# Layer-1 ReLU of the first two batch tiles shared between ScalarE and VectorE, with the matching TensorE waits

A Trainium2 kernel in raw Bass, reviewed for correctness before it was run.

## The reference

~~~python
import numpy as np
import jax
import jax.numpy as jnp
def _softmax(x, axis=-1):
    return jax.nn.softmax(x, axis=axis)
def _gelu(x):
    return jax.nn.gelu(x, approximate=True)
def _silu(x):
    return jax.nn.silu(x)
def _sigmoid(x):
    return jax.nn.sigmoid(x)
def _layernorm(x, axis=-1, eps=1e-05):
    m = jnp.mean(x, axis=axis, keepdims=True)
    v = jnp.var(x, axis=axis, keepdims=True)
    return (x - m) / jnp.sqrt(v + eps)
def _scatter_add(tgt, idx, src, axis=0):
    return tgt.at[idx].add(src)
def _segment_sum(src, seg, n):
    return jax.ops.segment_sum(src, seg, n)
kernel_name = 'mk_dlrm_tower_d1_rec_r8_766735'
def setup_inputs(seed: int=0):
    np.random.seed(seed)
    _w = jnp.asarray
    def _rec_inputs():
        import jax
        import jax.numpy as jnp
        _tk = jax.random.key(seed)
        ids = jnp.stack([jax.random.randint(jax.random.fold_in(_tk, 200 + f), (512,), 0, v, jnp.int32) for f, v in enumerate([12500, 125000, 1250, 12500, 1000, 1000, 1000, 12500, 12500, 1250, 12500, 1250, 1000, 1250, 1250, 1250, 1000, 12500, 1250, 12500, 12500, 1250, 1250, 1000, 1250, 1250])], axis=1)
        tbl_0 = 0.05 * jax.random.normal(jax.random.fold_in(_tk, 500 + 0), (12500, 128), jnp.float32)
        tbl_1 = 0.05 * jax.random.normal(jax.random.fold_in(_tk, 500 + 1), (125000, 128), jnp.float32)
        tbl_2 = 0.05 * jax.random.normal(jax.random.fold_in(_tk, 500 + 2), (1250, 128), jnp.float32)
        tbl_3 = 0.05 * jax.random.normal(jax.random.fold_in(_tk, 500 + 3), (12500, 128), jnp.float32)
        tbl_4 = 0.05 * jax.random.normal(jax.random.fold_in(_tk, 500 + 4), (1000, 128), jnp.float32)
        tbl_5 = 0.05 * jax.random.normal(jax.random.fold_in(_tk, 500 + 5), (1000, 128), jnp.float32)
        tbl_6 = 0.05 * jax.random.normal(jax.random.fold_in(_tk, 500 + 6), (1000, 128), jnp.float32)
        tbl_7 = 0.05 * jax.random.normal(jax.random.fold_in(_tk, 500 + 7), (12500, 128), jnp.float32)
        tbl_8 = 0.05 * jax.random.normal(jax.random.fold_in(_tk, 500 + 8), (12500, 128), jnp.float32)
        tbl_9 = 0.05 * jax.random.normal(jax.random.fold_in(_tk, 500 + 9), (1250, 128), jnp.float32)
        tbl_10 = 0.05 * jax.random.normal(jax.random.fold_in(_tk, 500 + 10), (12500, 128), jnp.float32)
        tbl_11 = 0.05 * jax.random.normal(jax.random.fold_in(_tk, 500 + 11), (1250, 128), jnp.float32)
        tbl_12 = 0.05 * jax.random.normal(jax.random.fold_in(_tk, 500 + 12), (1000, 128), jnp.float32)
        tbl_13 = 0.05 * jax.random.normal(jax.random.fold_in(_tk, 500 + 13), (1250, 128), jnp.float32)
        tbl_14 = 0.05 * jax.random.normal(jax.random.fold_in(_tk, 500 + 14), (1250, 128), jnp.float32)
        tbl_15 = 0.05 * jax.random.normal(jax.random.fold_in(_tk, 500 + 15), (1250, 128), jnp.float32)
        tbl_16 = 0.05 * jax.random.normal(jax.random.fold_in(_tk, 500 + 16), (1000, 128), jnp.float32)
        tbl_17 = 0.05 * jax.random.normal(jax.random.fold_in(_tk, 500 + 17), (12500, 128), jnp.float32)
        tbl_18 = 0.05 * jax.random.normal(jax.random.fold_in(_tk, 500 + 18), (1250, 128), jnp.float32)
        tbl_19 = 0.05 * jax.random.normal(jax.random.fold_in(_tk, 500 + 19), (12500, 128), jnp.float32)
        tbl_20 = 0.05 * jax.random.normal(jax.random.fold_in(_tk, 500 + 20), (12500, 128), jnp.float32)
        tbl_21 = 0.05 * jax.random.normal(jax.random.fold_in(_tk, 500 + 21), (1250, 128), jnp.float32)
        tbl_22 = 0.05 * jax.random.normal(jax.random.fold_in(_tk, 500 + 22), (1250, 128), jnp.float32)
        tbl_23 = 0.05 * jax.random.normal(jax.random.fold_in(_tk, 500 + 23), (1000, 128), jnp.float32)
        tbl_24 = 0.05 * jax.random.normal(jax.random.fold_in(_tk, 500 + 24), (1250, 128), jnp.float32)
        tbl_25 = 0.05 * jax.random.normal(jax.random.fold_in(_tk, 500 + 25), (1250, 128), jnp.float32)
        _rk = jax.random.fold_in(_tk, 7)
        r_dense = -0.000520686 + 1.00062 * jax.random.normal(jax.random.fold_in(_rk, 101), (512, 128), jnp.float32)
        W_top1 = 0.0456912 * jax.random.normal(jax.random.fold_in(_tk, 801), (479, 512), jnp.float32)
        W_top2 = 0.0441942 * jax.random.normal(jax.random.fold_in(_tk, 802), (512, 256), jnp.float32)
        W_top3 = 0.0625 * jax.random.normal(jax.random.fold_in(_tk, 803), (256, 1), jnp.float32)
        b_top1 = jnp.zeros((512,), jnp.float32)
        b_top2 = jnp.zeros((256,), jnp.float32)
        return (r_dense, ids, tbl_0, tbl_1, tbl_2, tbl_3, tbl_4, tbl_5, tbl_6, tbl_7, tbl_8, tbl_9, tbl_10, tbl_11, tbl_12, tbl_13, tbl_14, tbl_15, tbl_16, tbl_17, tbl_18, tbl_19, tbl_20, tbl_21, tbl_22, tbl_23, tbl_24, tbl_25, W_top1, b_top1, W_top2, b_top2, W_top3)
    r_dense, ids, tbl_0, tbl_1, tbl_2, tbl_3, tbl_4, tbl_5, tbl_6, tbl_7, tbl_8, tbl_9, tbl_10, tbl_11, tbl_12, tbl_13, tbl_14, tbl_15, tbl_16, tbl_17, tbl_18, tbl_19, tbl_20, tbl_21, tbl_22, tbl_23, tbl_24, tbl_25, W_top1, b_top1, W_top2, b_top2, W_top3 = _rec_inputs()
    def _L0_rec_setup():
        import jax, jax.numpy as jnp
        import numpy as np
        B, NUM_EMBS, D = (2048, 26, 128)
        key = jax.random.key(seed)
        k1, k2 = jax.random.split(key)
        dense = jax.random.normal(k1, (B, D), dtype=jnp.float32)
        embs = jax.random.normal(k2, (B, NUM_EMBS, D), dtype=jnp.float32)
        return {'dense': dense, 'embs': embs}
    _L0_rec_all = _L0_rec_setup()
    _L0_rec_in = {k: v for k, v in _L0_rec_all.items() if k in ()}
    del _L0_rec_all
    return {'r_dense': r_dense, 'ids': ids, 'tbl_0': tbl_0, 'tbl_1': tbl_1, 'tbl_2': tbl_2, 'tbl_3': tbl_3, 'tbl_4': tbl_4, 'tbl_5': tbl_5, 'tbl_6': tbl_6, 'tbl_7': tbl_7, 'tbl_8': tbl_8, 'tbl_9': tbl_9, 'tbl_10': tbl_10, 'tbl_11': tbl_11, 'tbl_12': tbl_12, 'tbl_13': tbl_13, 'tbl_14': tbl_14, 'tbl_15': tbl_15, 'tbl_16': tbl_16, 'tbl_17': tbl_17, 'tbl_18': tbl_18, 'tbl_19': tbl_19, 'tbl_20': tbl_20, 'tbl_21': tbl_21, 'tbl_22': tbl_22, 'tbl_23': tbl_23, 'tbl_24': tbl_24, 'tbl_25': tbl_25, 'W_top1': W_top1, 'b_top1': b_top1, 'W_top2': W_top2, 'b_top2': b_top2, 'W_top3': W_top3}
def reference(r_dense, ids, tbl_0, tbl_1, tbl_2, tbl_3, tbl_4, tbl_5, tbl_6, tbl_7, tbl_8, tbl_9, tbl_10, tbl_11, tbl_12, tbl_13, tbl_14, tbl_15, tbl_16, tbl_17, tbl_18, tbl_19, tbl_20, tbl_21, tbl_22, tbl_23, tbl_24, tbl_25, W_top1, b_top1, W_top2, b_top2, W_top3):
    import jax
    import jax.numpy as jnp
    def _L0_rec_ref(dense, embs):
        import jax, jax.numpy as jnp
        import numpy as np
        B, NUM_EMBS, D = (2048, 26, 128)
        T = jnp.concatenate([dense[:, None, :], embs], axis=1)
        N = T.shape[1]
        Z = jnp.einsum('bnd,bmd->bnm', T, T)
        iu0, iu1 = jnp.triu_indices(N, k=1)
        return Z[:, iu0, iu1]
    e = jnp.stack([tbl_0[ids[:, 0]], tbl_1[ids[:, 1]], tbl_2[ids[:, 2]], tbl_3[ids[:, 3]], tbl_4[ids[:, 4]], tbl_5[ids[:, 5]], tbl_6[ids[:, 6]], tbl_7[ids[:, 7]], tbl_8[ids[:, 8]], tbl_9[ids[:, 9]], tbl_10[ids[:, 10]], tbl_11[ids[:, 11]], tbl_12[ids[:, 12]], tbl_13[ids[:, 13]], tbl_14[ids[:, 14]], tbl_15[ids[:, 15]], tbl_16[ids[:, 16]], tbl_17[ids[:, 17]], tbl_18[ids[:, 18]], tbl_19[ids[:, 19]], tbl_20[ids[:, 20]], tbl_21[ids[:, 21]], tbl_22[ids[:, 22]], tbl_23[ids[:, 23]], tbl_24[ids[:, 24]], tbl_25[ids[:, 25]]], axis=1)
    z = _L0_rec_ref(r_dense, e)
    z = z.reshape(z.shape[0], -1)
    h = jnp.concatenate([z, r_dense], axis=1)
    h = jnp.maximum(h @ W_top1 + b_top1, 0.0)
    h = jnp.maximum(h @ W_top2 + b_top2, 0.0)
    y = h @ W_top3
    return y
_drawn_inputs = setup_inputs
def setup_inputs(seed=0):
    import zlib
    import numpy as np
    out = dict(_drawn_inputs(seed))
    spreads = {'b_top1': (0.0, 0.1), 'b_top2': (0.0, 0.1)}
    factors = {}
    for name, (base, spread) in spreads.items():
        noise = np.random.default_rng([zlib.crc32(name.encode()), seed]).standard_normal(out[name].shape)
        drawn = base * np.exp(spread * noise) if base else spread * noise
        out[name] = jnp.asarray(drawn.astype(out[name].dtype))
    for name, factor in factors.items():
        out[name] = (out[name] * factor).astype(out[name].dtype)
    return out
~~~

## The kernel before

This version passed the check below.

~~~python
from contextlib import ExitStack
import concourse.bass as bass
from concourse import mybir
P = 128
BATCH = 512
TILES = BATCH // P
D = 128
SIZES = [12500, 125000, 1250, 12500, 1000, 1000, 1000, 12500, 12500, 1250, 12500, 1250, 1000, 1250, 1250, 1250, 1000,
         12500, 1250, 12500, 12500, 1250, 1250, 1000, 1250, 1250]
FIELDS = len(SIZES)
PLACES = FIELDS + 1
PAD = 32
SAMPLES = 4
H1 = 512
H2 = 256
ONEHOT = [4, 5, 6, 12, 16, 23, 2, 9, 11, 13, 14, 15, 18, 21]
K_OH = len(ONEHOT)
OH_ROWS = P
OH_CHUNKS = [-(-SIZES[f] // OH_ROWS) for f in ONEHOT]
KINDS = sorted(set(OH_CHUNKS))
MOST = max(OH_CHUNKS)
TABLES = 5
VECTOR_ROWS = [(3, 0)]
IDS = 6
HEADED = 1
HEAD = 4
PARTS = 3
HOTS = 8
LONE = 2
GROUP = 4
CHUNKS_PER_ROW = 3
CHUNKS_BEHIND = 14
GATHER_AFTER = {44: ("gram", 5)}
ACT_TABLES = [0, 1, 3, 5, 6, 7, 8, 9, 10, 11, 12, 13]
DENSE_AFTER = 5
COPIED_AFTER = 8
ROWS_AFTER = {4: [(0, 0)], 5: [(0, 1)], 6: [(0, 2)], 7: [(1, 0)], 8: [(1, 1)], 9: [(1, 2)], 10: [(2, 0)], 11: [(2, 1)],
              12: [(2, 2)]}
GATHERED = [f for f in range(FIELDS) if f not in ONEHOT]
PLACE_FIELDS = ONEHOT + GATHERED
FIRST = 1 + K_OH
ROW_TILES = TILES
LOOKUP_BANKS = 6
GROUPS = [(a, min(4, PLACES - a)) for a in range(FIRST, PLACES, 4)]
CHUNKS = 3
QUADS = P // PAD
LOW = FIELDS - QUADS * CHUNKS
SMALL = LOW - QUADS * CHUNKS
HIGH_ROWS = [LOW + CHUNKS * (g + 1) for g in range(QUADS)]
LOW_ROWS = [LOW - CHUNKS * g for g in range(QUADS)]
LOW_AT = [PAD - n for n in LOW_ROWS]
SMALL_AT = [PAD * (QUADS - SMALL + n) + HIGH_ROWS[QUADS - SMALL + n] for n in range(SMALL)]
MOVES = QUADS + SMALL
POOL_MOVES = 3
SHARED_MOVES = 3
PIECES = H2 // P
BLOCKS = H1 // P
BIAS_AT = PAD + HIGH_ROWS[1]
HALVES = 2
COUPLE = 2
COUPLED = PAD + FIELDS
GRAM_BANKS = 4
BANKS = 8
IN_TP = 3
LATE_HIGH = [0, TILES - 1]
HOMES = [0, 1, IN_TP, 0, 1, 0, 1, 0]
BANK = 512
QH = P // SAMPLES // HALVES
ACT_SAMPLES = 2
WARM_UP = 19
LOW_PARTS = {(i, 4 if OH_CHUNKS[i] == 8 else 6): (i + 1, 0, OH_CHUNKS[i + 1]) for i in range(K_OH - 1)}
LOW_PARTS.pop((0, 4))
LOW_PARTS.update({(0, 0): (0, 0, HEAD), (0, 6): (0, HEAD, OH_CHUNKS[0]), (1, 4): (1, 0, OH_CHUNKS[1]),
                  (1, 6): (2, 0, OH_CHUNKS[2])})
def timeline():
    steps = []
    for i in range(K_OH):
        steps.append(("onehot", 0, i))
        steps += [("rows", t, g) for t, g in ROWS_AFTER.get(i, [])]
    steps += [("rows", 3, 0), ("burst", 0, 0), ("gram", 0, 0), ("burst", 0, 1), ("gram", 0, 1), ("burst", 1, 0),
              ("gram", 1, 0), ("burst", 1, 1), ("gram", 1, 1), ("dense", 0, 0), ("burst", 2, 0), ("gram", 2, 0),
              ("layer1", 0, 0), ("layer1", 0, 1), ("rows", 3, 1), ("dense", 1, 0), ("layer2", 0, 0), ("rows", 3, 2),
              ("burst", 2, 1), ("gram", 2, 1), ("layer1", 1, 0), ("layer1", 1, 1), ("burst", 3, 0), ("gram", 3, 0),
              ("dense", 2, 0), ("layer2", 1, 0), ("burst", 3, 1), ("gram", 3, 1), ("layer1", 2, 0), ("layer1", 2, 1),
              ("dense", 3, 0), ("layer2", 2, 0), ("layer1", 3, 0), ("layer2", 3, 0), ("turn", 0, 0), ("layer3", 3, 0)]
    return steps
STEPS = timeline()
def banks_filled(step):
    return sum(kind == "rows" for kind, _, _ in STEPS[:STEPS.index(step) + 1])
def halves_before(n):
    return max([m + 1 for m in range(n) if HOMES[m] == HOMES[n]], default=0)
def rows_copied(n, vector):
    made = [(t, g) for kind, t, g in STEPS if kind == "rows"][:n]
    return sum((step in VECTOR_ROWS) == vector for step in made)
def first_hot(i):
    return sum(OH_CHUNKS[:i])
def ends_group(k):
    return k % GROUP == GROUP - 1 or k + 1 in [first_hot(i + 1) for i in range(K_OH)]
def groups_used(n):
    return sum(ends_group(k) for k in range(n - 1)) + 1
def chunks_first(j):
    return min(j * CHUNKS_PER_ROW - CHUNKS_BEHIND, first_hot(K_OH))
def split_parts(i, c):
    return i + min(i, HEADED) + (1 if i >= HEADED or c < HEAD else 2)
def by_both(t, u):
    return t == TILES - 1 and u % 2 == 1
def units_ready(t, u):
    if by_both(t, u):
        return u // 2 + 1
    return t + 1 + (u // 2 if t == TILES - 1 else 0)
def pair_of(i):
    return i - i % 2
def field_of(i, c):
    return pair_of(i) + c % 2
def row_chunk(i, c):
    return i % 2 * OH_CHUNKS[i] // 2 + c // 2
def looked_up(f):
    return first_hot(pair_of(f) + 2)
def ids_slot(f):
    return f % IDS
TABLE_OF = [i for i in range(K_OH) for _ in range(OH_CHUNKS[i])]
HOT_FIRST = [k for k in range(len(TABLE_OF)) if k < LONE or k % 2 == 0]
def hot_width(m):
    return 1 if HOT_FIRST[m] < LONE else 2
def by_scalar(m):
    i = TABLE_OF[HOT_FIRST[m]]
    return i in ACT_TABLES and HOT_FIRST[m] + 2 == first_hot(i + 1)
def hots_made(m, scalar):
    return sum(by_scalar(x) == scalar for x in range(m + 1))
def dlrm_tower(nc, dense, ids, ids_oh, tbls, small, w1, w2, tail, ends, out):
    f32, f32r, i32 = mybir.dt.float32, mybir.dt.float32r, mybir.dt.int32
    ALU, ACT = mybir.AluOpType, mybir.ActivationFunctionType
    with ExitStack() as ctx:
        def sb(name, shape, dt=f32):
            return ctx.enter_context(nc.sbuf_tensor(name, shape, dt))
        def pb(name, shape):
            return ctx.enter_context(nc.psum_tensor(name, shape, f32))
        def sem(name):
            return ctx.enter_context(nc.semaphore(name))
        idx = sb("idx", [P, TILES, len(GATHERED)], i32)
        dense_t = sb("dense_t", [D, BATCH])
        rows = sb("rows", [P, ROW_TILES, len(GATHERED), D])
        XT = sb("XT", [P, BATCH, PAD])
        Zt = sb("Zt", [P, TILES, CHUNKS, P])
        w1_sb = sb("w1_sb", [P, CHUNKS + 1, H1])
        w2_sb = sb("w2_sb", [P, BLOCKS, H2])
        tail_sb = sb("tail_sb", [P, 2, PIECES])
        ident = sb("ident", [P, P])
        ends_sb = sb("ends_sb", [P, 2, H2])
        y_column = sb("y_column", [P, TILES - 1])
        y = sb("y", [1, P])
        y_rows = sb("y_rows", [TILES - 1, P])
        ids_bc = sb("ids_bc", [OH_ROWS, IDS, BATCH], i32)
        rownum_i = sb("rownum_i", [OH_ROWS, len(KINDS), MOST], i32)
        rownum = sb("rownum", [OH_ROWS, len(KINDS), MOST])
        minus_row = sb("minus_row", [OH_ROWS, len(KINDS), MOST])
        table = sb("table", [OH_ROWS, TABLES, MOST * D])
        t_hi = sb("t_hi", [OH_ROWS, PARTS, MOST * D], f32r)
        t_lo = sb("t_lo", [OH_ROWS, PARTS, MOST * D], f32r)
        hot = sb("hot", [OH_ROWS, HOTS, BATCH], f32r)
        apart = sb("apart", [OH_ROWS, 2, 2 * BATCH])
        Zlow = table.rearrange("p t w -> p (t w)")[0:LOW, 0:2 * LOW * P].rearrange("p (t n b) -> p t n b", t=2, n=LOW)
        past_low = table.rearrange("p t w -> p (t w)")[:, 2 * LOW * P:2 * LOW * P + 2 * H2]
        h2 = past_low[:, 0:H2].rearrange("p (v b) -> p v b", v=PIECES)
        h2_sum_sb = past_low[:, H2:2 * H2]
        h1 = apart[:, :, 0:H1].rearrange("p t (u b) -> p t u b", b=P)
        banks_all = pb("banks_all", [P, BANKS, BANK])
        tp = banks_all[:, LOOKUP_BANKS:BANKS, :]
        work = banks_all[:, 0:LOOKUP_BANKS, :]
        gr = banks_all.rearrange("p (h k) (q n) -> p h (k q) n", k=HALVES, n=COUPLE * PAD)
        l2 = work[:, GRAM_BANKS, :]
        l1 = work[:, GRAM_BANKS + 1, :].rearrange("p (u b) -> p u b", b=P)
        idx_in, dense_in, w1_in, w2_in = sem("idx_in"), sem("dense_in"), sem("w1_in"), sem("w2_in")
        ids_in = [sem(f"ids_in{i}") for i in range(K_OH)]
        tail_in = [sem(f"tail_in{i}") for i in range(HEADED)]
        table_in = [sem(f"table_in{i}") for i in range(K_OH)]
        rows_in = [[sem(f"rows_in{t}_{g}") for g in range(len(GROUPS))] for t in range(TILES)]
        low_in = [sem(f"low_in{t}") for t in range(TILES)]
        tail_in_last, ends_in = sem("tail_in_last"), sem("ends_in")
        low_in_pool, y_out = [sem(f"low_in_pool{t}") for t in range(TILES)], sem("y_out")
        ident_zero, ident_ready, xt_ready, zt_ready = (
            sem("ident_zero"), sem("ident_ready"), sem("xt_ready"), sem("zt_ready"))
        iota_ready, rownum_ready = sem("iota_ready"), sem("rownum_ready")
        hi_ready, lo_ready, apart_ready = sem("hi_ready"), sem("lo_ready"), sem("apart_ready")
        hot_dve, hot_act, hot_used = sem("hot_dve"), sem("hot_act"), sem("hot_used")
        lookup_copied, last_copied, dense_copied = sem("lookup_copied"), sem("last_copied"), sem("dense_copied")
        lookup_dve = sem("lookup_dve")
        tp_full, tp_act, tp_dve = sem("tp_full"), sem("tp_act"), sem("tp_dve")
        gram_full, gram_dve, gram_act = sem("gram_full"), sem("gram_dve"), sem("gram_act")
        burst_done = sem("burst_done")
        low_dve, low_act = sem("low_dve"), sem("low_act")
        l1_part, l1_full, h1_ready, l2_full = sem("l1_part"), sem("l1_full"), sem("h1_ready"), sem("l2_full")
        h1_act, h2_act = sem("h1_act"), sem("h2_act")
        h2_sum, h2_ready, l3_full, y_ready = sem("h2_sum"), sem("h2_ready"), sem("l3_full"), sem("y_ready")
        turn_full, rows_ready, last_ready = sem("turn_full"), sem("rows_ready"), sem("last_ready")
        def lookup_bank(i):
            return work[:, (i - K_OH + GRAM_BANKS) % LOOKUP_BANKS, :]
        def l1_block(t, u):
            if t < TILES - 1:
                return l1[:, u, :]
            if u < COUPLE:
                return tp[:, u, 0:P]
            return work[:, u, 0:P]
        def l2_block(t, v):
            if t < TILES - 1:
                return l2[:, 0:H2] if t < TILES - 2 else work[:, GRAM_BANKS + 1, 0:H2]
            return work[:, 1 - v, 0:P]
        l3 = tp[0:1, 0, P:2 * P]
        y_turned = tp[0:TILES - 1, 1, P:2 * P]
        block = ctx.enter_context(nc.Block())
        def low_stars(queue, t, quadrants, moved):
            queue.wait_ge(low_dve, HALVES * (t + 1))
            queue.wait_ge(low_act, HALVES * (t + 1))
            queue.wait_ge(zt_ready, 1)
            for g in quadrants:
                n = LOW_ROWS[g]
                queue.dma_start(Zt[PAD * g + LOW_AT[g]:PAD * (g + 1), t, :, :].rearrange("n c b -> n (c b)"),
                                Zlow[0:n, t % 2, n - CHUNKS:n, :].rearrange("n c b -> n (c b)")).then_inc(moved, 16)
        @block.sync
        def _(sp):
            def table_ids(i):
                if i >= IDS:
                    sp.wait_ge(hot_used, groups_used(first_hot(i - IDS + 2)))
                sp.dma_start(ids_bc[:, ids_slot(i):ids_slot(i) + 2, :],
                             ids_oh[i:i + 2, :, :].rearrange("f p b -> p f b")).then_inc(ids_in[i], 16)
            sp.dma_start(idx[:], ids.rearrange("p (t f) -> p t f", t=TILES)).then_inc(idx_in, 16)
            for f in range(LONE):
                sp.dma_start(ids_bc[:, f, :], ids_oh[f, :, :]).then_inc(ids_in[f], 16)
            for i in range(K_OH):
                n = OH_CHUNKS[i]
                if i >= TABLES:
                    sp.wait_ge(lo_ready, split_parts(i - TABLES, MOST))
                for part, (c0, c1) in enumerate([(0, HEAD), (HEAD, n)] if i < HEADED else [(0, n)]):
                    if i == 0 and part == 0:
                        continue
                    sp.dma_start(table[:, i % TABLES, c0 * D:c1 * D],
                                 small[i][:, c0 * D:c1 * D]).then_inc(table_in[i] if part == 0 else tail_in[i], 16)
                if i > 0 and pair_of(i) == i:
                    table_ids(i)
                if i == DENSE_AFTER:
                    sp.dma_start(dense_t[:], dense).then_inc(dense_in, 16)
            sp.dma_start(w1_sb[:], w1).then_inc(w1_in, 16)
            sp.dma_start(w2_sb[:], w2.rearrange("(j p) k -> p j k", p=P)).then_inc(w2_in, 16)
            sp.dma_start(tail_sb[:], tail).then_inc(tail_in_last, 16)
            sp.dma_start(ends_sb[:], ends.broadcast_to((P, 2 * H2)).rearrange("p (e k) -> p e k", e=2)).then_inc(ends_in, 16)
            for t in range(TILES):
                low_stars(sp, t, range(QUADS - (SHARED_MOVES if t == TILES - 1 else POOL_MOVES)), low_in[t])
                for n, at in enumerate(SMALL_AT):
                    sp.dma_start(Zt[at:at + 1, t, n:SMALL, :],
                                 Zlow[n:n + 1, t % 2, n:SMALL, :]).then_inc(low_in[t], 16)
            sp.wait_ge(rows_ready, 1)
            sp.dma_start(out[0:(TILES - 1) * P, :].rearrange("(t p) o -> t (p o)", t=TILES - 1), y_rows[:]).then_inc(y_out, 16)
            sp.wait_ge(last_ready, 1)
            sp.dma_start(out[(TILES - 1) * P:BATCH, :].rearrange("p o -> o p"), y[:]).then_inc(y_out, 16)
            sp.wait_ge(y_out, 16 * 2)
        @block.gpsimd
        def _(pool):
            nc.gpsimd.memset(ident[:], 0.0).then_inc(ident_zero, 1)
            for v, n in enumerate(KINDS):
                nc.gpsimd.iota(rownum_i[:, v, :], pattern=[[1, MOST]], base=0,
                               channel_multiplier=n).then_inc(iota_ready, 1)
            pool.wait_ge(ident_zero, 1)
            nc.gpsimd.affine_select(out=ident[:], in_=ident[:], compare_op=ALU.not_equal, fill=1.0, base=0,
                                    pattern=[[-1, P]], channel_multiplier=1).then_inc(ident_ready, 1)
            nc.gpsimd.memset(Zt[:], 1.0).then_inc(zt_ready, 1)
            def row_turn(j):
                if 0 < chunks_first(j) and chunks_first(j - 1) < first_hot(K_OH):
                    pool.wait_ge(hot_used, groups_used(chunks_first(j)))
                if j in GATHER_AFTER:
                    kind, n = GATHER_AFTER[j]
                    if kind == "burst":
                        pool.wait_ge(burst_done, n)
                    else:
                        pool.wait_ge(gram_full, n)
            pool.wait_ge(idx_in, 16)
            for t in range(TILES):
                for g, (a, n) in enumerate(GROUPS):
                    for place in range(a, a + n):
                        f = PLACE_FIELDS[place - 1]
                        if (t, g, place) == (TILES - 1, len(GROUPS) - 1, a):
                            for early in range(2):
                                low_stars(nc.gpsimd, early, range(QUADS - POOL_MOVES, QUADS), low_in_pool[early])
                        row_turn(t * len(GATHERED) + place - FIRST)
                        nc.gpsimd.indirect_dma_start(
                            rows[:, t, place - FIRST, :], None, tbls[f],
                            bass.IndirectOffsetOnAxis(ap=idx[:, t, place - FIRST:place - FIRST + 1], axis=0)).then_inc(rows_in[t][g], 16)
            low_stars(nc.gpsimd, TILES - 2, range(QUADS - POOL_MOVES, QUADS), low_in_pool[TILES - 2])
            low_stars(nc.gpsimd, TILES - 1, range(QUADS - SHARED_MOVES, QUADS), low_in_pool[TILES - 1])
        @block.tensor
        def _(pe):
            banks, halves = 0, 0
            def from_dense(t, u):
                nc.tensor.matmul(l1_block(t, u), w1_sb[:, CHUNKS, u * P:(u + 1) * P], dense_t[:, t * P:(t + 1) * P],
                                 start=t == TILES - 1 or u == 0, stop=False)
            def from_pairs(t, u):
                for c in range(CHUNKS):
                    last = nc.tensor.matmul(l1_block(t, u), w1_sb[:, c, u * P:(u + 1) * P],
                                            Zt[:, t, c, :], start=False,
                                            stop=c == CHUNKS - 1 and (t == TILES - 1 or u == BLOCKS - 1))
                return last
            def couples(t, i, half, first, end):
                for q in range(first, end):
                    for s in range(0, SAMPLES, COUPLE):
                        b = t * P + (i * SAMPLES + s) * QH + COUPLE * q
                        last = nc.tensor.matmul(gr[PAD * s:PAD * s + COUPLED, half, q, 0:COUPLE * FIELDS],
                                                XT[:, b:b + COUPLE, :].rearrange("d s n -> d (s n)")[:, 0:COUPLED],
                                                XT[:, b:b + COUPLE, 1:PLACES], start=True, stop=True)
                return last
            def rows_moved(n):
                if rows_copied(n, False):
                    pe.wait_ge(tp_act, rows_copied(n, False))
                if rows_copied(n, True):
                    pe.wait_ge(tp_dve, rows_copied(n, True))
            pe.wait_ge(ident_ready, 1)
            for _ in range(WARM_UP):
                nc.tensor.transpose(l1[:, 0, :], ident[:], ident[:])
            for kind, t, i in STEPS:
                tile = slice(t * P, (t + 1) * P)
                bank = banks % 2
                if kind == "rows":
                    if banks >= 2:
                        rows_moved(banks - 1)
                    banks += 1
                if kind == "rows":
                    a, n = GROUPS[i]
                    if IN_TP in HOMES[:halves]:
                        pe.wait_ge(gram_dve, HOMES.index(IN_TP) + 1)
                        pe.wait_ge(gram_act, HOMES.index(IN_TP) + 1)
                    pe.wait_ge(rows_in[t][i], 16 * n)
                    for j in range(n):
                        last = nc.tensor.transpose(tp[:, bank, j * P:(j + 1) * P],
                                                   rows[:, t, a + j - FIRST, :], ident[:])
                    last.then_inc(tp_full, 1)
                elif kind == "onehot":
                    n = OH_CHUNKS[i]
                    if i + 1 >= LOOKUP_BANKS and pair_of(i) == i:
                        pe.wait_ge(lookup_copied, i - LOOKUP_BANKS + 2)
                    for c in range(n):
                        k = first_hot(i) + c
                        if c == 0 or (i < HEADED and c == HEAD):
                            pe.wait_ge(hi_ready, split_parts(i, c))
                            pe.wait_ge(lo_ready, split_parts(i, c))
                        if k in HOT_FIRST:
                            m = HOT_FIRST.index(k)
                            pe.wait_ge(hot_act if by_scalar(m) else hot_dve, hots_made(m, by_scalar(m)))
                        bank = lookup_bank(field_of(i, c))
                        nc.tensor.matmul(bank, t_hi[:, i % PARTS, c * D:(c + 1) * D], hot[:, k % HOTS, :],
                                         start=row_chunk(i, c) == 0, stop=False)
                        last = nc.tensor.matmul(bank, t_lo[:, i % PARTS, c * D:(c + 1) * D],
                                                hot[:, k % HOTS, :], start=False, stop=row_chunk(i, c) == n - 1)
                        if ends_group(k):
                            last.then_inc(hot_used, 1)
                elif kind == "burst":
                    rows_moved(banks_filled(("rows", t, len(GROUPS) - 1)))
                    if halves == 0:
                        pe.wait_ge(lookup_copied, K_OH - 2)
                        pe.wait_ge(last_copied, 1)
                        pe.wait_ge(lookup_dve, 1)
                        pe.wait_ge(dense_copied, 1)
                        pe.wait_ge(xt_ready, 1)
                    elif halves == 1:
                        pe.wait_ge(lookup_copied, K_OH - 1)
                        pe.wait_ge(lookup_dve, 2)
                    if HOMES[halves] == IN_TP:
                        rows_moved(banks)
                    if halves_before(halves):
                        pe.wait_ge(gram_dve, halves_before(halves))
                        pe.wait_ge(gram_act, halves_before(halves))
                    couples(t, i, HOMES[halves], 0, QH // 2).then_inc(burst_done, 1)
                elif kind == "gram":
                    couples(t, i, HOMES[halves], QH // 2, QH).then_inc(gram_full, 1)
                    halves += 1
                elif kind == "dense":
                    if t == 0:
                        pe.wait_ge(w1_in, 16)
                        pe.wait_ge(dense_in, 16)
                    elif t < TILES - 1:
                        pe.wait_ge(h1_ready, t)
                    else:
                        pe.wait_ge(gram_dve, HALVES * TILES - 1)
                        pe.wait_ge(gram_act, HALVES * TILES - 1)
                        rows_moved(banks)
                    for u in range(BLOCKS):
                        from_dense(t, u)
                elif kind == "layer1" and t == TILES - 1:
                    pe.wait_ge(gram_dve, HALVES * TILES)
                    pe.wait_ge(gram_act, HALVES * TILES)
                    pe.wait_ge(low_in[t], 16 * (MOVES - SHARED_MOVES))
                    pe.wait_ge(low_in_pool[t], 16 * SHARED_MOVES)
                    for u in range(BLOCKS):
                        from_pairs(t, u).then_inc(l1_full, 1)
                elif kind == "layer1":
                    if i == 0:
                        pe.wait_ge(gram_dve, HALVES * (t + 1))
                        pe.wait_ge(gram_act, HALVES * (t + 1))
                        pe.wait_ge(low_in[t], 16 * (MOVES - POOL_MOVES))
                        pe.wait_ge(low_in_pool[t], 16 * POOL_MOVES)
                    for u in range(i * BLOCKS // 2, (i + 1) * BLOCKS // 2):
                        last = from_pairs(t, u)
                    last.then_inc(l1_part, 1)
                elif kind == "layer2" and t < TILES - 1:
                    if t == 0:
                        pe.wait_ge(w2_in, 16)
                    elif t == 1:
                        pe.wait_ge(y_ready, 1)
                    pe.wait_ge(h1_ready, t + 1)
                    for u in range(BLOCKS):
                        last = nc.tensor.matmul(l2_block(t, 0), h1[:, t % 2, u, :], w2_sb[:, u, :], start=u == 0,
                                                stop=u == BLOCKS - 1)
                    last.then_inc(l2_full, 1)
                elif kind == "layer2":
                    for v in range(PIECES):
                        for u in range(BLOCKS):
                            if by_both(t, u):
                                pe.wait_ge(h1_act, units_ready(t, u))
                            else:
                                pe.wait_ge(h1_ready, units_ready(t, u))
                            last = nc.tensor.matmul(l2_block(t, v), w2_sb[:, u, v * P:(v + 1) * P],
                                                    h1[:, t % 2, u, :], start=u == 0, stop=u == BLOCKS - 1)
                        last.then_inc(l2_full, 1)
                elif kind == "layer3":
                    for v in range(PIECES):
                        if v == 0:
                            pe.wait_ge(h2_ready, 1)
                        else:
                            pe.wait_ge(h2_act, 1)
                        last = nc.tensor.matmul(l3, tail_sb[:, 1, v:v + 1], h2[:, v, :], start=v == 0,
                                                stop=v == PIECES - 1)
                    last.then_inc(l3_full, 1)
                elif kind == "turn":
                    pe.wait_ge(y_ready, TILES - 1)
                    nc.tensor.transpose(y_turned, y_column[:], ident[:]).then_inc(turn_full, 1)
        def column(s):
            return s % COUPLE * FIELDS
        def copy_low(copy, t, h, half, s):
            first = h * SAMPLES * QH + s // COUPLE * COUPLE * QH + s % COUPLE
            end = first + COUPLE * QH - 1
            return copy(Zlow[:, t % 2, :, first:end:COUPLE],
                        gr[PAD * s:PAD * s + LOW, half, :, column(s):column(s) + LOW].rearrange("n q m -> n m q"))
        def copy_high(copy, t, h, half, s):
            first = h * SAMPLES * QH + s // COUPLE * COUPLE * QH + s % COUPLE
            end = first + COUPLE * QH - 1
            for g, n in enumerate(HIGH_ROWS):
                last = copy(Zt[PAD * g:PAD * g + n, t, :, first:end:COUPLE],
                            gr[PAD * s:PAD * s + n, half, :, column(s) + n - CHUNKS:column(s) + n].rearrange("n q c -> n c q"))
            return last
        def copy_rows(copy, t, g):
            a, n = GROUPS[g]
            bank = (banks_filled(("rows", t, g)) - 1) % 2
            return copy(XT[:, t * P:(t + 1) * P, a:a + n],
                        tp[:, bank, 0:n * P].rearrange("p (n b) -> p b n", n=n))
        @block.scalar
        def _(act):
            halves = 0
            def high_part(i, c0, c1):
                act.wait_ge(tail_in[i] if i < HEADED and c0 else table_in[i], 16)
                if i >= PARTS:
                    act.wait_ge(hot_used, groups_used(first_hot(i - PARTS + 1)))
                nc.scalar.copy(t_hi[:, i % PARTS, c0 * D:c1 * D],
                               table[:, i % TABLES, c0 * D:c1 * D]).then_inc(hi_ready, 1)
            mine = [m for m in range(len(HOT_FIRST)) if by_scalar(m)]
            def mine_in(i):
                return [m for m in mine if TABLE_OF[HOT_FIRST[m]] == i]
            def distance(j):
                k, n = HOT_FIRST[mine[j]], hot_width(mine[j])
                i = TABLE_OF[k]
                f = field_of(i, 0)
                act.wait_ge(ids_in[f], 16)
                if f == 0:
                    act.wait_ge(ids_in[1], 16)
                act.wait_ge(rownum_ready, 2)
                if j >= 2:
                    act.wait_ge(hot_act, j - 1)
                c = row_chunk(i, k - first_hot(i))
                nc.scalar.activation(apart[:, j % 2, 0:n * BATCH].rearrange("p (f b) -> p f b", f=n),
                                     ids_bc[:, ids_slot(f):ids_slot(f) + n, :], ACT.Abs,
                                     bias=minus_row[:, KINDS.index(OH_CHUNKS[i]), c:c + 1]).then_inc(apart_ready, 1)
            def one_hot(m):
                j = mine.index(m)
                k, n = HOT_FIRST[m], hot_width(m)
                act.wait_ge(apart_ready, j + 1)
                if k >= HOTS:
                    act.wait_ge(hot_used, groups_used(k + n - HOTS))
                nc.scalar.activation(hot[:, k % HOTS:k % HOTS + n, :],
                                     apart[:, j % 2, 0:n * BATCH].rearrange("p (f b) -> p f b", f=n), ACT.Relu, bias=1.0,
                                     scale=-1.0).then_inc(hot_act, 1)
                if 0 < j < len(mine) - 1:
                    distance(j + 1)
            def copy_lookups(f):
                act.wait_ge(hot_used, groups_used(looked_up(f)))
                if f == K_OH - 1:
                    nc.scalar.copy(XT[:, 0:P, 1 + f], lookup_bank(f)[:, 0:P]).then_inc(last_copied, 1)
                    nc.scalar.copy(XT[:, P:BATCH, 1 + f], lookup_bank(f)[:, P:BATCH]).then_inc(lookup_copied, 1)
                else:
                    nc.scalar.copy(XT[:, :, 1 + f], lookup_bank(f)).then_inc(lookup_copied, 1)
            nc.scalar.dma_start(table[:, 0, 0:HEAD * D], small[0][:, 0:HEAD * D]).then_inc(table_in[0], 16)
            high_part(0, 0, HEAD)
            distance(0)
            high_part(0, HEAD, OH_CHUNKS[0])
            for kind, t, i in STEPS:
                if kind == "onehot":
                    if 1 < i < K_OH - 2:
                        high_part(i + 2, 0, OH_CHUNKS[i + 2])
                    for m in mine_in(i):
                        one_hot(m)
                        if i == 0:
                            high_part(1, 0, OH_CHUNKS[1])
                            distance(1)
                    if i <= 1:
                        high_part(i + 2, 0, OH_CHUNKS[i + 2])
                    if i > 1:
                        copy_lookups(i - 2)
                    if i == K_OH - 1:
                        copy_lookups(i)
                elif kind == "gram":
                    if halves == 0:
                        act.wait_ge(zt_ready, 1)
                    if i == 0 and t >= 2:
                        act.wait_ge(low_in[t - 2], 16 * (MOVES - POOL_MOVES))
                        act.wait_ge(low_in_pool[t - 2], 16 * POOL_MOVES)
                    act.wait_ge(gram_full, halves + 1)
                    first, second = range(SAMPLES - ACT_SAMPLES, SAMPLES)
                    copy_low(nc.scalar.copy, t, i, HOMES[halves], first)
                    copy_low(nc.scalar.copy, t, i, HOMES[halves], second).then_inc(low_act, 1)
                    if t in LATE_HIGH and i == 1:
                        copy_high(nc.scalar.copy, t, 0, HOMES[halves - 1], second).then_inc(gram_act, 1)
                    copy_high(nc.scalar.copy, t, i, HOMES[halves], first)
                    if t not in LATE_HIGH or i == 1:
                        copy_high(nc.scalar.copy, t, i, HOMES[halves], second).then_inc(gram_act, 1)
                    halves += 1
                elif kind == "rows" and (t, i) not in VECTOR_ROWS:
                    act.wait_ge(tp_full, banks_filled((kind, t, i)))
                    copy_rows(nc.scalar.copy, t, i).then_inc(tp_act, 1)
                elif kind == "layer1" and t == TILES - 1:
                    act.wait_ge(l2_full, t - 1)
                    for u in range(1, BLOCKS, 2):
                        act.wait_ge(l1_full, 1 + u)
                        nc.scalar.activation(h1[:, t % 2, u, :], l1_block(t, u), ACT.Relu).then_inc(h1_act, 1)
                elif kind == "layer2" and t == TILES - 1:
                    act.wait_ge(tail_in_last, 16)
                    act.wait_ge(l2_full, t + PIECES)
                    nc.scalar.activation(h2[:, 1, :], l2_block(t, 1), ACT.Relu,
                                         bias=tail_sb[:, 0, 1:2]).then_inc(h2_act, 1)
        @block.vector
        def _(dve):
            halves = 0
            nc.vector.memset(XT[:, :, PLACES:PAD], 0.0).then_inc(xt_ready, 1)
            dve.wait_ge(iota_ready, len(KINDS))
            nc.vector.tensor_copy(rownum[:], rownum_i[:]).then_inc(rownum_ready, 1)
            nc.vector.tensor_scalar(minus_row[:], rownum_i[:], -1.0, None, ALU.mult).then_inc(rownum_ready, 1)
            dve.wait_ge(rownum_ready, 2)
            def low_part(i, c0, c1):
                dve.wait_ge(hi_ready, split_parts(i, c0))
                if i >= PARTS:
                    dve.wait_ge(hot_used, groups_used(first_hot(i - PARTS + 1)))
                nc.vector.tensor_tensor(t_lo[:, i % PARTS, c0 * D:c1 * D], table[:, i % TABLES, c0 * D:c1 * D],
                                        t_hi[:, i % PARTS, c0 * D:c1 * D].bitcast(f32),
                                        ALU.subtract).then_inc(lo_ready, 1)
            def end_tile(t):
                if t == 0:
                    dve.wait_ge(ends_in, 16)
                else:
                    dve.wait_ge(y_ready, t)
                dve.wait_ge(l2_full, t + 1)
                nc.vector.tensor_tensor(h2_sum_sb[:], l2_block(t, 0), ends_sb[:, 0, :], ALU.add).then_inc(h2_sum, 1)
                dve.wait_ge(h2_sum, t + 1)
                nc.vector.scalar_tensor_tensor(out=h2_sum_sb[:], in0=h2_sum_sb[:], scalar=0.0, in1=ends_sb[:, 1, :],
                                               op0=ALU.max, op1=ALU.mult,
                                               accum_out=y_column[:, t:t + 1]).then_inc(y_ready, 1)
            def units_done(t):
                if t >= 2:
                    dve.wait_ge(l2_full, t - 1)
                dve.wait_ge(l1_part, 2 * (t + 1))
                nc.vector.tensor_scalar(h1[:, t % 2, :, :], l1[:], 0.0, None, ALU.max).then_inc(h1_ready, 1)
            low_part(*LOW_PARTS[0, 0])
            for kind, t, i in STEPS:
                if kind == "onehot":
                    f = field_of(i, 0)
                    dve.wait_ge(ids_in[f], 16)
                    for c in range(OH_CHUNKS[i]):
                        if (i, c) in LOW_PARTS and i + c:
                            low_part(*LOW_PARTS[i, c])
                        k = first_hot(i) + c
                        if k not in HOT_FIRST or by_scalar(HOT_FIRST.index(k)):
                            continue
                        n = hot_width(HOT_FIRST.index(k))
                        if k == 1:
                            dve.wait_ge(ids_in[1], 16)
                        if k >= HOTS:
                            dve.wait_ge(hot_used, groups_used(k + n - HOTS))
                        v, at, slot = KINDS.index(OH_CHUNKS[i]), row_chunk(i, c), ids_slot(f) + c % 2
                        nc.vector.tensor_scalar(hot[:, k % HOTS:k % HOTS + n, :], ids_bc[:, slot:slot + n, :],
                                                rownum[:, v, at:at + 1], None, ALU.is_equal).then_inc(hot_dve, 1)
                    if i == K_OH - 1:
                        dve.wait_ge(hot_used, groups_used(looked_up(i - 1)))
                        nc.vector.tensor_copy(XT[:, 0:P, i], lookup_bank(i - 1)[:, 0:P]).then_inc(lookup_dve, 1)
                        nc.vector.tensor_copy(XT[:, P:BATCH, i], lookup_bank(i - 1)[:, P:BATCH]).then_inc(lookup_dve, 1)
                    if i == COPIED_AFTER:
                        dve.wait_ge(dense_in, 16)
                        nc.vector.tensor_copy(XT[:, :, 0], dense_t[:]).then_inc(dense_copied, 1)
                elif kind == "rows" and (t, i) in VECTOR_ROWS:
                    dve.wait_ge(tp_full, banks_filled((kind, t, i)))
                    copy_rows(nc.vector.tensor_copy, t, i).then_inc(tp_dve, 1)
                elif kind == "gram":
                    if halves == 0:
                        dve.wait_ge(zt_ready, 1)
                    if i == 0 and t >= 2:
                        dve.wait_ge(low_in[t - 2], 16 * (MOVES - POOL_MOVES))
                        dve.wait_ge(low_in_pool[t - 2], 16 * POOL_MOVES)
                    dve.wait_ge(gram_full, halves + 1)
                    first, second = range(SAMPLES - ACT_SAMPLES)
                    copy_low(nc.vector.tensor_copy, t, i, HOMES[halves], first)
                    copy_low(nc.vector.tensor_copy, t, i, HOMES[halves], second).then_inc(low_dve, 1)
                    if t in LATE_HIGH and i == 1:
                        copy_high(nc.vector.tensor_copy, t, 0, HOMES[halves - 1], second).then_inc(gram_dve, 1)
                    copy_high(nc.vector.tensor_copy, t, i, HOMES[halves], first)
                    if t == TILES - 1 and i == 1:
                        units_done(t - 1)
                    if t not in LATE_HIGH or i == 1:
                        copy_high(nc.vector.tensor_copy, t, i, HOMES[halves], second).then_inc(gram_dve, 1)
                    halves += 1
                elif kind == "layer1" and i == (1 if t < TILES - 1 else 0):
                    if t < TILES - 2:
                        units_done(t)
                    elif t == TILES - 1:
                        dve.wait_ge(l2_full, t - 1)
                        for u in range(0, BLOCKS, 2):
                            dve.wait_ge(l1_full, 1 + u)
                            nc.vector.tensor_scalar(h1[:, t % 2, u, :], l1_block(t, u), 0.0, None,
                                                    ALU.max).then_inc(h1_ready, 1)
                            if u == 0:
                                end_tile(TILES - 2)
                elif kind == "layer2" and t < TILES - 2:
                    end_tile(t)
                elif kind == "layer2" and t == TILES - 1:
                    dve.wait_ge(tail_in_last, 16)
                    dve.wait_ge(l2_full, t + 1)
                    nc.vector.tensor_scalar(h2[:, 0, :], l2_block(t, 0), tail_sb[:, 0, 0:1], 0.0,
                                            ALU.add, ALU.max).then_inc(h2_ready, 1)
                elif kind == "layer3":
                    dve.wait_ge(l3_full, 1)
                    nc.vector.tensor_copy(y[:], l3).then_inc(last_ready, 1)
                elif kind == "turn":
                    dve.wait_ge(turn_full, 1)
                    nc.vector.tensor_copy(y_rows[:], y_turned).then_inc(rows_ready, 1)
def kernel(**inputs):
    import numpy as np
    import concourse.bacc as bacc
    from concourse import mybir as mb
    from concourse.bass_utils import run_bass_kernel_spmd as run
    nc = bacc.Bacc("TRN2", target_bir_lowering=False, num_devices=1)
    place_of = {0: 0, **{f + 1: 1 + i for i, f in enumerate(PLACE_FIELDS)}}
    top1 = np.asarray(inputs["W_top1"])
    w1 = np.zeros((P, CHUNKS + 1, H1), top1.dtype)
    pairs = [sorted((place_of[n], place_of[m])) for n in range(PLACES) for m in range(n + 1, PLACES)]
    for row, (n, m) in enumerate(pairs):
        if m > LOW:
            g, c = divmod(m - LOW - 1, CHUNKS)
            w1[PAD * g + n, c] = top1[row]
        elif m > SMALL:
            g, c = divmod(m - SMALL - 1, CHUNKS)
            g = QUADS - 1 - g
            w1[PAD * g + LOW_AT[g] + n, c] = top1[row]
        else:
            w1[SMALL_AT[n], m - 1] = top1[row]
    w1[BIAS_AT, CHUNKS - 1] = np.asarray(inputs["b_top1"])
    w1[:, CHUNKS] = top1[len(pairs):]
    ids = np.asarray(inputs["ids"])
    arrays = {"dense": np.asarray(inputs["r_dense"]).T, "ids": ids[:, GATHERED].reshape(TILES, P, -1).transpose(1, 0, 2).reshape(P, -1), "ids_oh": np.broadcast_to(ids[:, ONEHOT].T[:, None, :], (K_OH, OH_ROWS, BATCH)), "w1": w1, "w2": inputs["W_top2"],
              "tail": np.stack([np.asarray(inputs["b_top2"]).reshape(PIECES, P).T,
                                np.asarray(inputs["W_top3"]).reshape(PIECES, P).T], axis=1),
              "ends": np.concatenate([np.asarray(inputs["b_top2"]).reshape(1, H2),
                                      np.asarray(inputs["W_top3"]).reshape(1, H2)], axis=1)}
    arrays.update({f"tbl_{f}": inputs[f"tbl_{f}"] for f in GATHERED})
    chunks = []
    for i, f in enumerate(ONEHOT):
        padded = np.zeros((OH_ROWS * OH_CHUNKS[i], D), np.asarray(inputs[f"tbl_{f}"]).dtype)
        padded[:SIZES[f]] = np.asarray(inputs[f"tbl_{f}"])
        chunks.append(padded.reshape(OH_ROWS, OH_CHUNKS[i], D))
    for i, n in enumerate(OH_CHUNKS):
        f = pair_of(i)
        part = slice((i - f) * n // 2, (i - f + 1) * n // 2)
        table = np.stack([chunks[f][:, part], chunks[f + 1][:, part]], axis=2)
        arrays[f"small_{i}"] = table.reshape(OH_ROWS, n * D)
    arrays = {n: np.ascontiguousarray(a) for n, a in arrays.items()}
    aps = {n: nc.dram_tensor(n, a.shape, mb.dt.from_np(a.dtype), kind="ExternalInput").ap() for n, a in arrays.items()}
    out = nc.dram_tensor("y_out_dram", (BATCH, 1), mb.dt.float32, kind="ExternalOutput").ap()
    dlrm_tower(nc, aps["dense"], aps["ids"], aps["ids_oh"], {f: aps[f"tbl_{f}"] for f in GATHERED},
               [aps[f"small_{i}"] for i in range(K_OH)], aps["w1"], aps["w2"], aps["tail"], aps["ends"], out)
    r = run(nc, [arrays], core_ids=[0])
    return r.results[0]["y_out_dram"]
~~~

## The change

The layer-1 activation of tiles 0 and 1 used to be one VectorE instruction over all four 128-column blocks. The change gives blocks 0 and 1 to ScalarE as a Relu activation and leaves blocks 2 and 3 to VectorE, so both engines evacuate the layer-1 accumulator at once and layer 2 can start sooner. TensorE now also waits on `h1_act` before it reuses the layer-1 bank and before layer 2 reads `h1`. The last tile's `h1_act` thresholds are raised by `len(HALVED)`.

~~~diff
--- before.py
+++ after.py
@@ -62,8 +62,9 @@
 GRAM_BANKS = 4
 BANKS = 8
 IN_TP = 3
 LATE_HIGH = [0, TILES - 1]
+HALVED = [0, 1]
 HOMES = [0, 1, IN_TP, 0, 1, 0, 1, 0]
 BANK = 512
 QH = P // SAMPLES // HALVES
 ACT_SAMPLES = 2
@@ -375,8 +376,9 @@
                         pe.wait_ge(w1_in, 16)
                         pe.wait_ge(dense_in, 16)
                     elif t < TILES - 1:
                         pe.wait_ge(h1_ready, t)
+                        pe.wait_ge(h1_act, t)
                     else:
                         pe.wait_ge(gram_dve, HALVES * TILES - 1)
                         pe.wait_ge(gram_act, HALVES * TILES - 1)
                         rows_moved(banks)
@@ -403,17 +405,19 @@
                         pe.wait_ge(w2_in, 16)
                     elif t == 1:
                         pe.wait_ge(y_ready, 1)
                     pe.wait_ge(h1_ready, t + 1)
+                    if t in HALVED:
+                        pe.wait_ge(h1_act, t + 1)
                     for u in range(BLOCKS):
                         last = nc.tensor.matmul(l2_block(t, 0), h1[:, t % 2, u, :], w2_sb[:, u, :], start=u == 0,
                                                 stop=u == BLOCKS - 1)
                     last.then_inc(l2_full, 1)
                 elif kind == "layer2":
                     for v in range(PIECES):
                         for u in range(BLOCKS):
                             if by_both(t, u):
-                                pe.wait_ge(h1_act, units_ready(t, u))
+                                pe.wait_ge(h1_act, len(HALVED) + units_ready(t, u))
                             else:
                                 pe.wait_ge(h1_ready, units_ready(t, u))
                             last = nc.tensor.matmul(l2_block(t, v), w2_sb[:, u, v * P:(v + 1) * P],
                                                     h1[:, t % 2, u, :], start=u == 0, stop=u == BLOCKS - 1)
@@ -530,8 +534,11 @@
                     halves += 1
                 elif kind == "rows" and (t, i) not in VECTOR_ROWS:
                     act.wait_ge(tp_full, banks_filled((kind, t, i)))
                     copy_rows(nc.scalar.copy, t, i).then_inc(tp_act, 1)
+                elif kind == "layer1" and t in HALVED and i == 1:
+                    act.wait_ge(l1_part, 2 * (t + 1))
+                    nc.scalar.activation(h1[:, t % 2, 0:COUPLE, :], l1[:, 0:COUPLE, :], ACT.Relu).then_inc(h1_act, 1)
                 elif kind == "layer1" and t == TILES - 1:
                     act.wait_ge(l2_full, t - 1)
                     for u in range(1, BLOCKS, 2):
                         act.wait_ge(l1_full, 1 + u)
@@ -570,9 +577,11 @@
             def units_done(t):
                 if t >= 2:
                     dve.wait_ge(l2_full, t - 1)
                 dve.wait_ge(l1_part, 2 * (t + 1))
-                nc.vector.tensor_scalar(h1[:, t % 2, :, :], l1[:], 0.0, None, ALU.max).then_inc(h1_ready, 1)
+                first = COUPLE if t in HALVED else 0
+                nc.vector.tensor_scalar(h1[:, t % 2, first:BLOCKS, :], l1[:, first:BLOCKS, :], 0.0, None,
+                                        ALU.max).then_inc(h1_ready, 1)
             low_part(*LOW_PARTS[0, 0])
             for kind, t, i in STEPS:
                 if kind == "onehot":
                     f = field_of(i, 0)
~~~

## The check

The check is the build for the chip, then a run in the instruction-level simulator with its race detector on. The run must end, and the outputs must be finite and agree with the reference within bounds. The ways it can end:

A. it passes
B. a data race: two accesses to the same memory (SBUF, PSUM or DRAM) that nothing orders, a PSUM bank conflict among them
C. a semaphore race: a wait that different increments can meet, or an increment or clear that is not ordered with a wait and can change what the wait sees
D. deadlock or hang: instructions wait on each other for ever, whether the build finds the cycle, the simulator stops, or the run times out
E. NaN or inf turns up in an output or on the way
F. wrong values: finite, but they differ from the reference by more than the check allows
G. a read of memory that was never written or still holds another tile's data, or an access out of bounds
H. the build refuses the kernel: no space, an operand or instruction that the hardware rules do not allow, or a check of the builder such as low-precision accumulation
I. the chip stops the program with an error

## The review, before the run

**PSUM bank of `l1` (least trust).** `l1` is `work[:, GRAM_BANKS + 1, :]`, which is bank 5. Its four blocks are 128 fp32 columns each, so together they fill one 2 KiB bank.

After the change ScalarE reads `l1[:, 0:COUPLE, :]`, columns 0–255 on all 128 partitions. VectorE reads `l1[:, first:BLOCKS, :]` with `first = 2`, columns 256–511 on the same partitions. Both are released by the same condition, `wait_ge(l1_part, 2 * (t + 1))`. Nothing orders one read against the other, so they will usually start together.

The bytes are disjoint and both are reads, so there is no byte-level hazard. The Trainium skill's page "PSUM — Partial Sum Buffer" says, however, that two different engines in one bank × 32-partition quadrant collide. It includes a ScalarE read against a VectorE read, even at disjoint columns.

The rest of the kernel stays clear of this:
- Gram copies give VectorE samples 0–1 (partitions 0–63) and ScalarE samples 2–3 (partitions 64–127). They share banks but never quadrants.
- The last tile's `l1_block` uses banks 6, 7, 2 and 3, one per block.
- The last tile's two layer-2 pieces use banks 1 and 0.
- The final lookups 12 and 13 sit in banks 2 and 3.
- Row copies take whole alternate banks.

The new pair is the first unordered ScalarE/VectorE access to one bank and quadrant. Whether the detector counts read against read is the open question.

**TensorE against `l1`.** `dense` for t = 1, 2 overwrites bank 5 and waits `h1_ready >= t` and the new `h1_act >= t`. Both readers are therefore finished. Between the release and that wait TensorE writes only banks 6–7 (`rows`) or gram banks 0–1. Layer 2 of tile 2 also lands in bank 5, but only after `h1_ready >= 3`, and `dense` 2 already waited `h1_act >= 2`. Safe.

**`h1_act` counts.** ScalarE adds 1 at (0,1), 1 at (1,1), then 2 in the last tile, reaching 1, 2, 3, 4. Layer 2 for t = 0, 1 waits for 1 and 2. The last tile waits `len(HALVED) + units_ready`: u = 1 gives 3 and u = 3 gives 4. All increments come from one in-order engine. Exact.

**`h1_ready` counts.** There is still one increment per `units_done`, then two in the last tile: 1, 2, 3, then 4 and 5. The waits `units_ready(3,0)=4` and `units_ready(3,2)=5` are unchanged.

**`h1` slots.**
- Slot 0 is rewritten by VectorE for t = 2 after `l2_full >= 1`. Layer 2 of tile 0 waited on both engines, so ScalarE's write and TensorE's read are covered.
- Slot 1 is rewritten in the last tile after `l2_full >= 2`, on both engines.
- `h1` aliases `apart`. ScalarE's last reads of `apart` signal `hot_act`, TensorE waits for every such hot, and `l1_part` follows. The new ScalarE write is ordered.

**Deadlock.** ScalarE now stops at step `("layer1", 0, 1)` until `l1_part >= 2`. Before that point TensorE needs `gram_act >= 2`, `low_in[0]` and `low_in_pool[0]`. ScalarE supplied its part in gram steps it has already finished. The Pool queue issues tile 0's low moves before its `gram_full >= 5` wait, and step (2,0) is the fifth gram. At (1,1) TensorE needs `gram_act >= 4` and tile 1's moves, also from earlier steps. No cycle.

**Shapes and numerics.** Both sides of each instruction are [128, 2, 128] fp32. Blocks 0:2 and 2:4 cover 0:4 once. `ACT.Relu` without a bias is already used on the last tile, and the layer-1 bias still enters through the ones row of `Zt`. Accumulation flags are untouched.

**Verdict.** Synchronisation by address is complete. What remains is the unordered two-engine access to bank 5, twice per run.

A 0.35, B 0.58, C 0.01, D 0.02, E 0.005, F 0.01, G 0.005, H 0.01, I 0.01

Forecast: B

## The result

The version failed with a data race.

~~~text
PsumBankConflict: PSUM bank conflict (core 0): Activation READ(banks_all) and the earlier DVE READ(banks_all) both use PSUM bank 5, partitions 0-31, and nothing orders them: the earlier instruction is DVE instruction #126 and engine Activation is only synchronized with DVE instructions through #95. Two engines may not access one 2048-byte PSUM bank within the same 32-partition quadrant at the same time, reads included and whether or not their bytes overlap (here partitions 0-127 on DVE and 0-127 on Activation): the bank is one single-ported RAM per partition and the hardware does not arbitrate. On trn2 the NEFF runs to completion and NRT reports TRAINIUM_NC_ERROR_TYPE_PSUM_COLLISION (NRT_EXEC_COMPLETED_WITH_ERR, code 1004), a colliding read can return corrupted data and a colliding Activation or DVE write is mostly dropped; measured for every pairing of a PE write, an Activation read or write and a DVE read or write in one block, clean across quadrants and across banks. Order the two with a semaphore wait, or put them on different banks. (neuron-cc's scheduler fences such pairs, in a pass concourse does not run; Tile serializes the accesses to each PSUM bank.)
Prior Instruction I-1725 : DVE TensorScalarPtr wait:S[l1_part]>=2 out=[dt.float32@apart_set+256:[[2048, 128], [1, 256]]] in=[dt.float32@banks_all_set+2816:[[4096, 128], [1, 256]], 0] op0=AluOpType.max reverse0=False op1=AluOpType.bypass reverse1=False apply_transpose=False is_tensor_scalar_addr=False is_scalar_tensor_tensor=False is_tensor_tensor_scan=False negate_second_output=False  update:S[h1_ready]++1
Current Instruction I-1444 : ACT Activation wait:S[l1_part]>=2 out=[dt.float32@apart_set:[[2048, 128], [1, 256]]] in=[dt.float32@banks_all_set+2560:[[4096, 128], [1, 256]], 0, 1, 0] func=ActivationFunctionType.Relu  update:S[h1_act]++1
~~~

## Why

The fault is a pair of reads. ScalarE's new line reads `l1[:, 0:COUPLE, :]`, and VectorE's changed line in `units_done` reads `l1[:, first:BLOCKS, :]` with `first = COUPLE`. `l1` is `work[:, GRAM_BANKS + 1, :]`, which is bank 5, and its four 128-column fp32 blocks fill that one 2 KiB bank. Splitting by block therefore splits the columns of a single bank, and both halves cover all 128 partitions.

The addresses in the message agree. A bank is 512 fp32, so bank 5 starts at 5 × 512 = 2560, which is the ScalarE offset. The VectorE offset is 2816 = 2560 + 256, block 2 of the same bank. Both patterns are `[[4096, 128], [1, 256]]`: the same 128 partitions and 256 columns each.

Both instructions carry `wait:S[l1_part]>=2`. Since the wait is `2 * (t + 1)`, this is t = 0, and the VectorE output offset of 256 in `apart` fits slot 0, block 2. TensorE raises `l1_part`, and that one event releases both readers. It tells ScalarE only about VectorE work that TensorE had waited for beforehand, directly or through another queue, such as the work behind `gram_dve`. It cannot cover a VectorE instruction that itself waits on `l1_part`. Hence ScalarE is synchronised through VectorE #95 while the conflicting read is #126. Which statement #95 is cannot be told from the message.

The version before had no such pair: VectorE alone read all of `l1`.

The other changed lines do not cause the fault. The new `h1_act` waits on TensorE, together with the `h1_ready` waits beside them, order layer 2 and the next `dense` after both readers, but never one reader against the other. The `len(HALVED)` offset keeps the last tile's counts right.

No repair is shown. The smallest one the evidence supports is one wait in the new ScalarE branch, before the activation (not run):

`act.wait_ge(h1_ready, t + 1)`

VectorE's increment of `h1_ready` is attached to the `tensor_scalar` that reads bank 5, so this orders the two reads for t = 0 and t = 1. VectorE reaches `units_done(t)` without needing anything ScalarE does after this branch, so no cycle is added. By the code it removes this conflict, but the two halves then run one after the other, so the intended overlap is lost. Restoring the single VectorE instruction, without the ScalarE branch and the new `h1_act` waits and counts, would also remove it.

Keeping the overlap with this split by columns needs the two halves in different banks. Giving each engine two quadrants would also satisfy the rule, but each engine would then still stream all 512 columns.

The message reports one pair. It does not show the t = 1 pair, which has the same construction, nor whether anything else would fail later.

## On a chip

It would do harm on a chip if the two reads overlap in time, which nothing in the code prevents. The Trainium skill's PSUM page reports ScalarE-read against VectorE-read in one bank and quadrant, at disjoint columns too, as measured: the run completes with status 1004 and colliding reads mostly get wrong data. The tool message gives the same status and says that a colliding read can return corrupted data; this kernel itself was not run on a chip.

## The review in hindsight

The forecast was right. The deciding step was to turn `l1` into a bank number and the two slices into columns of that bank, and then to ask what ordered the readers: "Both are released by the same condition, `wait_ge(l1_part, 2 * (t + 1))`." The message repeats that bank and that wait.

The chance for A was too generous. The review called it "the open question" whether the detector counts read against read, although the skill page it cited counts such pairs on the chip explicitly and way B of the check names a PSUM bank conflict. The rest of the kernel, with gram copies split by quadrant, already pointed the same way.

One detail was wrong. Between the release of `l1` and the next `dense`, the review has TensorE write "gram banks 0–1". The half in that interval is (3, 0), the seventh, with `HOMES[6] = 1`, and `gr` maps home 1 to banks 2 and 3. The conclusion stands, since bank 5 is not touched.

## What to carry to other kernels

When one engine's PSUM evacuation is split between ScalarE and VectorE, compute the bank and the 32-partition quadrants of each half. Disjoint columns of one bank do not separate them, and two reads collide as a read and a write do. A shared wait on the producer orders each reader after the producer and leaves the readers unordered between themselves. Separate them by bank or quadrant, or make one engine wait on a semaphore that the other engine's own read instruction raises.
